# Reallocation of PSUM banks in the dense path among window-count units, count-by-y products and the tail, with the product schedule that follows from it

A Trainium2 kernel in raw Bass, reviewed for correctness before it was run.

## The reference

~~~python
import numpy as np
import jax
import jax.numpy as jnp
def _softmax(x, axis=-1):
    return jax.nn.softmax(x, axis=axis)
def _gelu(x):
    return jax.nn.gelu(x, approximate=True)
def _silu(x):
    return jax.nn.silu(x)
def _sigmoid(x):
    return jax.nn.sigmoid(x)
def _layernorm(x, axis=-1, eps=1e-05):
    m = jnp.mean(x, axis=axis, keepdims=True)
    v = jnp.var(x, axis=axis, keepdims=True)
    return (x - m) / jnp.sqrt(v + eps)
def _scatter_add(tgt, idx, src, axis=0):
    return tgt.at[idx].add(src)
def _segment_sum(src, seg, n):
    return jax.ops.segment_sum(src, seg, n)
kernel_name = 'mk_gnn_preln_d2_gnn_r8_128614'
def setup_inputs(seed: int=0):
    np.random.seed(seed)
    _w = jnp.asarray
    def _rec_inputs():
        import jax
        import jax.numpy as jnp
        _gk = jax.random.key(seed)
        x = -0.0005121 + 1.001 * jax.random.normal(jax.random.fold_in(_gk, 1), (12500, 64), jnp.float32)
        src = jax.random.randint(jax.random.fold_in(_gk, 2), (400000,), 0, 12500, jnp.int32)
        dst = jax.random.randint(jax.random.fold_in(_gk, 3), (400000,), 0, 12500, jnp.int32)
        _o = jnp.argsort(dst, stable=True)
        src = src[_o]
        dst = dst[_o]
        edge_attr_16 = 0.000196303 + 1.00016 * jax.random.normal(jax.random.fold_in(_gk, 12), (400000, 16), jnp.float32)
        edge_type_16 = jax.random.randint(jax.random.fold_in(_gk, 14), (400000,), 0, 16, jnp.int32)
        return (x, src, dst, edge_attr_16, edge_type_16)
    x, src, dst, edge_attr_16, edge_type_16 = _rec_inputs()
    def _L0_gnn_setup():
        import jax, jax.numpy as jnp
        import numpy as np
        N_NODES = 6250
        N_EDGES = 100000
        D_IN = 64
        D_OUT = 64
        NUM_RELS = 16
        key = jax.random.key(seed)
        k1, k2, k3, k4, k5 = jax.random.split(key, 5)
        feat = jax.random.normal(k1, (N_NODES, D_IN), dtype=jnp.float32)
        weight = jax.random.normal(k2, (NUM_RELS, D_IN, D_OUT), dtype=jnp.float32) * 0.05
        src = jax.random.randint(k3, (N_EDGES,), 0, N_NODES, dtype=jnp.int32)
        dst = jax.random.randint(k4, (N_EDGES,), 0, N_NODES, dtype=jnp.int32)
        etypes = jax.random.randint(k5, (N_EDGES,), 0, NUM_RELS, dtype=jnp.int32)
        return {'feat': feat, 'weight': weight, 'src': src, 'dst': dst, 'etypes': etypes}
    _L0_gnn_all = _L0_gnn_setup()
    _L0_gnn_in = {k: v for k, v in _L0_gnn_all.items() if k in ('weight',)}
    del _L0_gnn_all
    def _L1_gnn_setup():
        import jax, jax.numpy as jnp
        import numpy as np
        N_NODES = 12500
        N_EDGES = 200000
        IN_CH = 64
        OUT_CH = 64
        EDGE_DIM = 16
        key = jax.random.key(seed)
        ks = jax.random.split(key, 8)
        x = jax.random.normal(ks[0], (N_NODES, IN_CH), dtype=jnp.float32)
        edge_index = jax.random.randint(ks[1], (2, N_EDGES), 0, N_NODES, dtype=jnp.int64)
        edge_attr = jax.random.normal(ks[2], (N_EDGES, EDGE_DIM), dtype=jnp.float32)
        W_l = jax.random.normal(ks[3], (IN_CH, OUT_CH), dtype=jnp.float32) / np.sqrt(IN_CH)
        b_l = jnp.zeros((OUT_CH,), dtype=jnp.float32)
        W_r = jax.random.normal(ks[4], (IN_CH, OUT_CH), dtype=jnp.float32) / np.sqrt(IN_CH)
        W_e = jax.random.normal(ks[5], (EDGE_DIM, OUT_CH), dtype=jnp.float32) / np.sqrt(EDGE_DIM)
        b_e = jax.random.normal(ks[6], (OUT_CH,), dtype=jnp.float32) * 0.01
        return {'x': x, 'edge_index': edge_index, 'edge_attr': edge_attr, 'W_l': W_l, 'b_l': b_l, 'W_r': W_r, 'W_e': W_e, 'b_e': b_e}
    _L1_gnn_all = _L1_gnn_setup()
    _L1_gnn_in = {k: v for k, v in _L1_gnn_all.items() if k in ('W_l', 'b_l', 'W_r', 'W_e', 'b_e')}
    del _L1_gnn_all
    return {'x': x, 'src': src, 'dst': dst, 'edge_attr_16': edge_attr_16, 'edge_type_16': edge_type_16, 'L0_gnn_weight': _L0_gnn_in['weight'], 'L1_gnn_W_l': _L1_gnn_in['W_l'], 'L1_gnn_b_l': _L1_gnn_in['b_l'], 'L1_gnn_W_r': _L1_gnn_in['W_r'], 'L1_gnn_W_e': _L1_gnn_in['W_e'], 'L1_gnn_b_e': _L1_gnn_in['b_e']}
def reference(x, src, dst, edge_attr_16, edge_type_16, L0_gnn_weight, L1_gnn_W_l, L1_gnn_b_l, L1_gnn_W_r, L1_gnn_W_e, L1_gnn_b_e):
    import jax
    import jax.numpy as jnp
    def _L0_gnn_ref(feat, weight, src, dst, etypes):
        import jax, jax.numpy as jnp
        import numpy as np
        N_NODES = 6250
        N_EDGES = 100000
        D_IN = 64
        D_OUT = 64
        NUM_RELS = 16
        num_rels = weight.shape[0]
        h_src = feat[src]
        msg = jnp.zeros((h_src.shape[0], weight.shape[2]), dtype=feat.dtype)
        for r in range(num_rels):
            mask = etypes == r
            msg = msg + h_src * mask[:, None].astype(feat.dtype) @ weight[r]
        out = jax.ops.segment_sum(msg, dst, num_segments=feat.shape[0])
        return out
    def _L1_gnn_ref(x, edge_index, edge_attr, W_l, b_l, W_r, W_e, b_e):
        import jax, jax.numpy as jnp
        import numpy as np
        N_NODES = 12500
        N_EDGES = 200000
        IN_CH = 64
        OUT_CH = 64
        EDGE_DIM = 16
        N = x.shape[0]
        row, col = (edge_index[0], edge_index[1])
        x_j = x[row]
        agg = jax.ops.segment_sum(x_j, col, num_segments=N)
        cnt = jax.ops.segment_sum(jnp.ones((row.shape[0],), x.dtype), col, num_segments=N)
        mean = agg / jnp.maximum(cnt, 1.0)[:, None]
        out = mean @ W_l + b_l + x @ W_r
        e = edge_attr @ W_e + b_e
        out = out + jnp.zeros_like(out).at[col].set(e)
        return out
    edge_index = jnp.stack([src, dst])
    h = jnp.maximum(_layernorm(x, axis=-1), 0.0)
    x = x + _L0_gnn_ref(h, L0_gnn_weight, src, dst, edge_type_16)
    h = jnp.maximum(_layernorm(x, axis=-1), 0.0)
    x = x + _L1_gnn_ref(h, edge_index, edge_attr_16, L1_gnn_W_l, L1_gnn_b_l, L1_gnn_W_r, L1_gnn_W_e, L1_gnn_b_e)
    return x
_drawn_inputs = setup_inputs
def setup_inputs(seed=0):
    import zlib
    import numpy as np
    out = dict(_drawn_inputs(seed))
    spreads = {'L1_gnn_b_l': (0.0, 0.1)}
    factors = {'L1_gnn_b_e': 8.0}
    for name, (base, spread) in spreads.items():
        noise = np.random.default_rng([zlib.crc32(name.encode()), seed]).standard_normal(out[name].shape)
        drawn = base * np.exp(spread * noise) if base else spread * noise
        out[name] = jnp.asarray(drawn.astype(out[name].dtype))
    for name, factor in factors.items():
        out[name] = (out[name] * factor).astype(out[name].dtype)
    return out
~~~

## The kernel before

This version passed the check below.

Parts that the change does not touch are left out, as marked.

~~~python
from contextlib import ExitStack
import concourse.bass as bass
from concourse import mybir
ALU = mybir.AluOpType
ACT = mybir.ActivationFunctionType
AX = mybir.AxisListType.X
F32 = mybir.dt.float32
I32 = mybir.dt.int32
U32 = mybir.dt.uint32
BF16 = mybir.dt.bfloat16
P = 128
G = 5
NG = 5
K = G * NG
WIN = 128
TB = 7
EPS = 1e-5
WD = 2
GRAIN = 16
WU = 2
WINS = 16
def gnn_two_layers(nc, x, src, dst, edge_attr, edge_type, w_rel, w_l, b_l, w_r, w_e, b_e, out):
    N, D = x.shape
    E = src.shape[0]
    R = w_rel.shape[0]
    A = edge_attr.shape[1]
    S = E // (P * K)
    NT = -(-N // P)
    NN = NT * P
    FULL = N // P
    PART = N - FULL * P
    WB = P // WD
    UB = WB // WU
    NP = NT // 2
    HW = NT * WD
    RUNS = E // GRAIN
    NODE_BITS = (N - 1).bit_length()
    MAXRUN = RUNS - P // GRAIN
    AHEAD = 3
    RUNS_AT, KEY_STEPS = 16, 9
    RING, UNIT_BANKS = WINS // WU, (2, 3, 4)
    SLOTS = S * NG
    UNITS = (NT + 2) * UB
    BANK_TILES = 4
    NB = NT // TB
    CNT = D
    M0 = D + 1 + A
    HALF = R * D // 2
    assert S * P * K == E and NB * TB == NT and NB % 2 == 0 and HALF == 512
    assert FULL == NT - 1 and S <= P and WIN == P and NT % 2 == 0 and WD == 2 and 2 * NODE_BITS < 32
    FP, FR = 125, RUNS // 125
    HC = 5
    assert FP * FR == RUNS and FR % (2 * HC) == 0
    HOLD = TB * P
    ROOM = HOLD + 3 * P
    DRIFT = P
    PER = N // S
    assert PER * S == N
    ready = [min(S, -(-(HOLD * (n + 1) + DRIFT) // PER)) for n in range(NB)]
    batch_of = [min(n for n in range(NB) if s < ready[n]) for s in range(S)]
    shift_at = [ready[n] * NG + 1 for n in range(NB)]
    def unit_slot(b, u):
        return ((b + 2) * UB + u) * SLOTS // UNITS
    units_at = [[(b, u) for b in range(-2, NT) for u in range(UB) if unit_slot(b, u) == c] for c in range(SLOTS)]
    full_at = [unit_slot(b, UB - 1) for b in range(NT)]
    turn_at = [unit_slot(2 * m - 1, UB - 1) - 1 for m in range(NP)]
    runs_at = [NG] + [unit_slot(2 * m - 2, RUNS_AT) for m in range(1, NP)]
    taken = set(turn_at) | {c + 1 for c in turn_at}
    mid_at = []
    for n in range(NB):
        def free_from(c, more):
            while any(c + i in taken for i in range(more + 1)):
                c += 1
            return c
        at = {"x1a": free_from(shift_at[n] + 1, 1)}
        at["x1b"] = free_from(at["x1a"] + 2, 1)
        at["sq"] = at["x1b"] + 2
        at["std"] = at["sq"] + 1
        at["norm"] = at["std"] + 1
        at["h"] = at["norm"] + 1
        at["hTa"] = free_from(at["h"] + 1, 1)
        at["hTb"] = free_from(at["hTa"] + 2, 1)
        at["pend"] = at["hTb"] + 2
        at["basea"] = free_from(at["hTb"] + 2, 2)
        at["baseb"] = free_from(at["basea"] + 3, 2)
        at["split"] = at["baseb"] + 3
        at["done"] = at["split"] + 2
        mid_at.append(at)
    bank_uses = sorted([(turn_at[m], "turn", m) for m in range(NP)]
                       + [(mid_at[n][k], k, n) for n in range(NB) for k in ("x1a", "x1b", "hTa", "hTb", "basea", "baseb")])
    bank_use = {(k, i): order for order, (c, k, i) in enumerate(bank_uses)}
    LAST = mid_at[NB - 1]["done"]
    early = [sum(mid_at[n]["done"] <= full_at[b] + 1 for n in range(NB)) for b in range(NT)]
    first_early = min(b for b in range(NT) if early[b])
    assert all(early[b] for b in range(first_early, NT)) and max(early) < NB
    EACH, MOST_TILES, ROOM_TILES, STORE_SLOTS, LOAD_SLOTS = 26, 28, TB, 4, 3
    ROOMS, ROOM_SB = 6, -(-ROOM_TILES * P // K)
    HEAD, HEAD_WHOLE = 5, 3
    done = [0] * NT
    mults = []
    mults_at = [[] for c in range(LAST)]
    early_mult = {}
    for c in range(LAST):
        left = EACH
        while left:
            if not mults or mults[-1]["at"] == mults[-1]["t1"]:
                if len(mults) >= 2 and mults[-2]["end"] + 2 > c:
                    break
                b = first_early + len(early_mult)
                if b < NT and c > full_at[b]:
                    mults.append({"b": b, "t0": 0, "at": 0, "t1": early[b] * TB, "early": True})
                    early_mult[b] = len(mults) - 1
                else:
                    known = sum(mid_at[n]["done"] <= c for n in range(NB)) * TB
                    least = 3 * TB if c < SLOTS - 65 else 2 * TB if c < SLOTS - 20 else TB
                    can = [b for b in range(HEAD_WHOLE, NT) if c >= full_at[b] + STORE_SLOTS + LOAD_SLOTS
                           and c > mid_at[b // TB]["split"] and (b < first_early or b in early_mult)
                           and known - done[b] >= least]
                    if not can or not ROOM_SB * NG + LOAD_SLOTS <= c < SLOTS - AHEAD - 2:
                        break
                    b = max(can, key=lambda b: (min(known - done[b], MOST_TILES), -b))
                    mults.append({"b": b, "t0": done[b], "at": done[b], "t1": min(known, done[b] + MOST_TILES),
                                  "early": False})
            m = mults[-1]
            n = min(left, m["t1"] - m["at"])
            mults_at[c].append((len(mults) - 1, m["at"], m["at"] + n))
            left -= n
            m["at"] += n
            if m["at"] == m["t1"]:
                m["end"] = c
                done[m["b"]] = m["t1"]
    for b, k in early_mult.items():
        assert full_at[b] < mults[k]["end"] <= full_at[b] + 6 and mults[k]["end"] + 1 < mid_at[b // TB]["pend"]
    late_mults = [k for k, m in enumerate(mults) if not m["early"]]
    late_pieces = [(k, t) for k in late_mults for t in range(mults[k]["t0"], mults[k]["t1"], ROOM_TILES)]
    late_piece = {piece: i for i, piece in enumerate(late_pieces)}
    late_load_at = [[] for c in range(SLOTS)]
    for c in range(LAST):
        for k, t0, t1 in mults_at[c]:
            for t in range(t0, t1):
                if (k, t) in late_piece:
                    late_load_at[c - LOAD_SLOTS].append(late_piece[k, t])
    PIECE = NT // 2
    LATE = (NB - 1) * TB
    cuts = [[c for c in (done[b], PIECE, LATE if b < HEAD else NT) if c >= done[b]] for b in range(NT)]
    pieces = [(b, t0, t1) for b in range(HEAD) for t0, t1 in zip(cuts[b], cuts[b][1:]) if t0 < t1]
    N_HEAD = len(pieces)
    pieces += [(b, LATE, NT) for b in range(HEAD)]
    pieces += [(b, t0, t1) for b in range(HEAD, NT) for t0, t1 in zip(cuts[b], cuts[b][1:]) if t0 < t1]
    last_piece = [max(i for i, piece in enumerate(pieces) if piece[0] == b) for b in range(NT)]
    PLACES, WORK_PLACES, TAIL_BANKS = 7, 3, (2, 3, 4, 0, 1)
    table0 = nc.dram_tensor("rel_table", (NN * R, D), F32, kind="Internal").ap()
    table1 = nc.dram_tensor("y_table", (NN, D), F32, kind="Internal").ap()
    ends = nc.dram_tensor("edge_ends", (E,), I32, kind="Internal").ap()
    runs = nc.dram_tensor("edge_runs", (RUNS, P), I32, kind="Internal").ap()
    counts = [nc.dram_tensor(f"counts{h}", (NT // 2 * P, NT * P), BF16, kind="Internal").ap() for h in range(2)]
    with ExitStack() as ctx:
        def sb(name, shape, dt=F32):
            return ctx.enter_context(nc.sbuf_tensor(name, shape, dt))
        def sem(name):
            return ctx.enter_context(nc.semaphore(name))
        SUMC = NN + WIN
        arena = sb("arena", [P, 2 * SUMC + 3 * NT * D // 2])
        sum0, sum1, work = arena[:, 0:SUMC], arena[:, SUMC:2 * SUMC], arena[:, 2 * SUMC:]
        x_sb = sb("x_sb", [P, NT, D])
        idx, rel, last = (work[:, i * S * K:(i + 1) * S * K].rearrange("p (s k) -> p s k", k=K) for i in range(3))
        idx = idx.bitcast(I32)
        packed = rel.bitcast(I32)
        y3 = work[:, :].bitcast(BF16).rearrange("p (t c) -> p t c", t=NT)
        msg = sb("msg", [P, K, M0])
        onehot = sb("onehot", [P, K, WIN])
        attr = sb("attr", [P, K, A])
        istage = sb("istage", [P, K], I32)
        iota_i = sb("iota_i", [P, WIN], I32)
        iota_c = sb("iota_c", [P, 1], I32)
        iota = sb("iota", [P, WIN])
        iota_w = sb("iota_w", [P, WIN])
# ... lines 178 to 193 left out
        WIN_F = (P + HW) // 2
        MID = 3 * TB * D
        IN_BATCH = 11
# ... lines 197 to 241 left out
        y3d = arena[:, o:o + NT * 3 * D // 2].bitcast(BF16).rearrange("p (t c) -> p t c", t=NT)
        pend = arena[:, o:o + NT * 3 * D // 2].rearrange("p (t c) -> p t c", t=NT)[:, :, 0:D]
        o += NT * 3 * D // 2
        IN_ARENA = WINS - IN_BATCH
        assert o + IN_ARENA * WIN_F <= 2 * SUMC
        wins = [arena[:, o + i * WIN_F:o + (i + 1) * WIN_F].bitcast(BF16) for i in range(IN_ARENA)]
        wins += [batch[:, MID + i * WIN_F:MID + (i + 1) * WIN_F].bitcast(BF16) for i in range(IN_BATCH)]
# ... lines 249 to 251 left out
        red2 = wrel_flat[:, P:2 * P].rearrange("p (b d) -> p b d", b=2)
        places = [work[:, i * PIECE * P // 2:(i + 1) * PIECE * P // 2].bitcast(BF16) for i in range(WORK_PLACES)]
        places += [cblk_f[:, h, i * PIECE * P:(i + 1) * PIECE * P] for h in range(2) for i in range(2)]
        ps = ctx.enter_context(nc.psum_tensor("ps", [P, 8, 512], F32))
# ... lines 256 to 301 left out
        NSTEPS = 6
        NORM = ["sum", "cen", "sq", "var", "std", "rstd", "norm"]
        FA = family("table", NORM + ["hT", "relu", "rows", "actout", "dveout"])
        FB = family("mid", NORM + ["cols", "sumT", "x1", "cnt", "inv", "h", "hT", "back", "sign", "bias", "base",
                                   "y", "yhi", "xbase", "res1", "ymid", "ylow", "bank", "evicted", "mean", "pend"])
        FC = family("fin", ["cols1", "turned", "mean", "res"])
        FK = family("keys", ["staged", "own"])
        FU = family("unit", ["onehots", "done", "out"])
        FE = family("mult", ["done", "parts", "piece", "res"])
        roomed = [sem(f"roomed{q}") for q in range(ROOMS)]
        FT = family("tail", ["piece"])
        got_runs = sem("got_runs")
        cstored = [sem(f"cstored{h}") for h in range(2)]
        cloaded = [sem(f"cloaded{q}") for q in range(PLACES)]
        tstored = [sem(f"tstored{b}") for b in range(TB)]
        ystored = [sem(f"ystored{b}") for b in range(2)]
        LY = [family(f"ly{n}", ["free", "staged", "oh", "win", "acc", "attr", "attr_used"]) for n in range(2)]
# ... lines 319 to 324 left out
        MOST = S * -(-N // WIN)
# ... lines 326 to 366 left out
            eng.wait_ge(FB["evicted"], bank_use[kind, i] + 1)
        def has_pend(n):
            return (n + 1) * TB > first_early
        def pends(n):
            return sum(has_pend(i) for i in range(n + 1))
        def half_tiles(h):
            return (0, BANK_TILES) if h == "a" else (BANK_TILES, TB)
        def sum_cols(n, r0, r1, t0, t1):
            return sums2[n % 2][r0:r1, t0 * P:t1 * P]
        def bank_cols(r, t0, t1, c0, c1):
            return ps[0:r, 7, :].rearrange("p (t c) -> p t c", c=P)[:, 0:t1 - t0, c0:c1]
        def slots(v, s, g):
            return v[:, bass.ds(s, 1), g * G:g * G + G].rearrange("p s k -> p (s k)")
        def tiles(v, n):
            return v[:, bass.ds(n * TB, TB), :]
        def node_cols(v, r0, r1, n):
            return v[r0:r1, bass.ds(n * TB * P, TB * P)].rearrange("r (t p) -> r t p", p=P)
        def tile_cols(b, h, c):
            return ps[:, 4 * b + 2 * h:4 * b + 2 * h + 2, :].rearrange("p q c -> p (q c)")[:, 0:TB * P].rearrange(
                "p (t c) -> p t c", c=P)[:, :, 0:c]
        def spread(v):
            return v.unsqueeze(2).broadcast_to([P, TB, D])
        def unit_cols(b, u):
            q = UNIT_BANKS[(b * UB + u) % len(UNIT_BANKS)]
            return ps[:, q, :].rearrange("p (w c) -> p w c", w=WU)[:, :, 0:HW]
        def mult_bank(k):
            return ps[:, 5 + k % 2, 0:3 * D]
        def room_read(eng, i):
            k, t = late_pieces[i]
            if t + ROOM_TILES >= mults[k]["t1"]:
                eng.wait_ge(FE["done"], k + 1)
            else:
                eng.wait_ge(FE["piece"], i + 1 - sum(j < k for j in late_mults))
        def tail_bank(b):
            return ps[:, TAIL_BANKS[b % len(TAIL_BANKS)], 0:3 * D]
        def gather_group(pool, ly, got, table, t, g):
            pool.wait_ge(ly["staged"], t * NG + (g + 1))
            pool.nop(nofuse=True)
            for k in range(g * G, g * G + G):
                pool.indirect_dma_start(
                    msg[:, k, 0:D], None, table,
                    bass.IndirectOffsetOnAxis(ap=istage[:, k:k + 1].bitcast(U32), axis=0)).then_inc(got[g], 16)
        def product_group(pe, ly, got, rows, t, g, bank=0, attr_by_act=False):
            pe.wait_ge(got[g], (t + 1) * (16 * G))
            pe.wait_ge(ly["oh"], t * NG + (g + 1))
            if attr_by_act:
                pe.wait_ge(ly["attr_used"], t * NG + (g + 2))
            for k in range(g * G, g * G + G):
                mm = pe.matmul(ps[0:rows, bank, 0:WIN], msg[:, k, 0:rows], onehot[:, k, :],
                               start=(k == 0), stop=(k == K - 1))
            mm.then_inc(ly["free"], 1)
        def stage_group(ly, s, t, g, eng, copy):
            eng.wait_ge(ly["free"], t * NG + (g + 1))
            copy(istage[:, g * G:g * G + G], slots(idx, s, g)).then_inc(ly["staged"], 1)
        def window_group(dve, ly, rows, s, t, g, attr_by_act=False):
            dve.wait_ge(ly["free"], t * NG + (g + 1))
            if rows > D and not attr_by_act:
                if g == 0:
                    dve.wait_ge(ly["attr"], (t + 1) * 16)
# ... lines 426 to 450 left out
        FIND_STEPS, MARK_STEPS, BEFORE_STEPS = 9, 7, 2
# ... lines 452 to 540 left out
        def norm_step(dve, f, n, h, k):
# ... lines 542 to 545 left out
            if k == 1:
                dve.wait_ge(f["sum"], n + 1)
                if f is FB and n_from(n, 2):
                    dve.wait_ge(ystored[h], (n - h) * 8)
                nc.vector.scalar_tensor_tensor(out=cen[:, h], in0=spread(stat[:, h, 0, :]), scalar=-1.0 / D, in1=xin,
                                               op0=ALU.mult, op1=ALU.add).then_inc(f["cen"], 1)
            if k == 2:
                dve.wait_ge(f["cen"], n + 1)
                if f is FB and n_from(n, 2):
                    dve.wait_ge(f["hT"], n - 1)
                nc.vector.tensor_tensor(sqr[:, h], cen[:, h], cen[:, h], ALU.mult).then_inc(f["sq"], 1)
# ... lines 557 to 562 left out
            if k == 5:
                dve.wait_ge(f["rstd"], n + 1)
                if f is FA and n_from(n, 2):
                    dve.wait_ge(f["hT"], n - 1)
                if f is FA:
# ... lines 568 to 631 left out
        def _(sp):
# ... lines 633 to 664 left out
            def load_piece(i):
                b, t0, t1 = pieces[i]
                if i < WORK_PLACES:
                    sp.wait_ge(got[0][NG - 1], S * 16 * G)
                    sp.wait_ge(LY[0]["attr_used"], SLOTS + 1)
                    sp.wait_ge(LY[0]["oh"], SLOTS)
                    room_read(sp, len(late_pieces) - 1)
                elif i < PLACES:
                    h = (i - WORK_PLACES) // 2
                    sp.wait_ge(cstored[h], NT // 2 * 16)
                    sp.wait_ge(FE["done"], early_mult[NT - 2 + h] + 1)
                else:
                    sp.wait_ge(FT["piece"], i - PLACES + 1)
                sp.dma_start(places[i % PLACES][:, 0:(t1 - t0) * P],
                             counts_of(b, t0, t1)).then_inc(cloaded[i % PLACES], 16)
            def load_room(i):
                k, t0 = late_pieces[i]
                b, t1 = mults[k]["b"], min(t0 + ROOM_TILES, mults[k]["t1"])
                sp.wait_ge(cstored[b % 2], stores_of(b) + 16)
                if i < ROOMS:
# ... lines 685 to 691 left out
            with sp.If(dense > 0):
                for c in range(-NG, SLOTS):
                    if c % NG == 1 and c // NG + 1 < S:
                        load_attr(c // NG + 1, c // NG + 1)
                    if c in full_at:
                        store_counts(full_at.index(c))
                    if c >= 0:
                        for i in late_load_at[c]:
                            load_room(i)
                    if c == SLOTS - AHEAD:
                        for i in range(WORK_PLACES):
                            load_piece(i)
                for i in range(WORK_PLACES, len(pieces)):
                    load_piece(i)
            with sp.Else():
# ... lines 707 to 717 left out
        def _(act):
# ... lines 719 to 738 left out
            def take_rows(m, q, n, h):
                for t in range(TB):
                    if n_from(m, 0):
# ... lines 742 to 744 left out
                        nc.scalar.copy(tbuf[:, t, 0], ps[:, 4 + 2 * ((q + t) % 2), :]).then_inc(FA["actout"], 1)
                    if t == 3 and before_end(n, 1):
                        deviation(act, FA, n + 1, 1 - h)
            deviation(act, FA, 0, 0)
# ... lines 749 to 754 left out
            def write_unit(b, u):
                h = b % 2
                if u == 0 and b >= 2:
                    act.wait_ge(cstored[h], stores_of(b))
                    if b - 2 >= first_early:
                        act.wait_ge(FE["done"], early_mult[b - 2] + 1)
                act.wait_ge(FU["done"], b * UB + (u + 1))
                nc.scalar.copy(
                    cblk[:, h, :, u * WU * WD:(u + 1) * WU * WD].rearrange("p t (w d) -> p w t d", d=WD),
                    unit_cols(b, u).rearrange("p w (t d) -> p w t d", d=WD)).then_inc(FU["out"], 1)
            def attr_group(s, g):
# ... lines 766 to 779 left out
            def take_y_half(n, half):
# ... lines 781 to 783 left out
                if has_pend(n):
                    act.wait_ge(FB["pend"], pends(n))
                nc.scalar.copy(mcen[:, t0:t1], bank_cols(P, t0, t1, D, 2 * D)).then_inc(FB["y"], 1)
                nc.scalar.copy(y3d[:, n * TB + t0:n * TB + t1, 0:D],
                               bank_cols(P, t0, t1, D, 2 * D)).then_inc(FB["y"], 1)
            def mid_slot(c):
                for n in range(NB):
                    at = mid_at[n]
                    if c == at["std"]:
                        act.wait_ge(FB["var"], n + 1)
# ... lines 794 to 803 left out
            with act.If(dense > 0):
                for b in range(TB):
                    act.wait_ge(tstored[b], 16 * NB)
                for c in range(AHEAD):
                    attr_group(0, c)
                for c in range(LAST):
                    s, g = (c + AHEAD) // NG, (c + AHEAD) % NG
                    if s < S:
# ... lines 812 to 814 left out
                    if c < SLOTS:
                        for b, u in units_at[c]:
                            if b >= 0:
                                write_unit(b, u)
                    if s < S and g == 0:
                        attr_group(s, g)
                for j in range(NB - 1):
# ... lines 822 to 862 left out
        def _(pe):
            def hist_step(c, q, first=False, end=False):
                pe.wait_ge(s_hoh, c + 1)
                for k in range(HC):
                    mm = pe.matmul(ps[:, 7, 0:NP], hoh[:, q, k, 0:P], hoh[:, q, k, P:P + NP],
                                   start=(k == 0 and first), stop=(k == HC - 1 and end))
                mm.then_inc(s_hmm, 1)
            HS = FR // HC
# ... lines 871 to 875 left out
            hist_step(HS - 2, 0)
            hist_step(HS - 1, 1, end=True)
            pe.wait_ge(s_hist, 1)
            pe.matmul(ps[0:NP, 6, 0:P], hist[:, :], ones[:, :], start=True, stop=True).then_inc(s_tot, 1)
# ... lines 880 to 920 left out
            def count_unit(b, u):
                pe.wait_ge(FU["onehots"], b * UB + (u + 1))
                if b * UB + u >= len(UNIT_BANKS):
                    pe.wait_ge(FU["out"], b * UB + u - len(UNIT_BANKS) + 1)
                for w in range(WU):
                    i = u % RING * WU + w
                    mm = pe.matmul(unit_cols(b, u)[:, w, :], oh_lo[i], oh_hi[i], start=True, stop=True)
                mm.then_inc(FU["done"], 1)
# ... lines 929 to 934 left out
            def mid_slot(c):
                for n in range(NB):
                    for half in "ab":
                        t0, t1 = half_tiles(half)
                        if c == mid_at[n]["x1" + half]:
                            pe.wait_ge(s_add, summed(n))
                            bank_free(pe, "x1" + half, n)
# ... lines 942 to 944 left out
                                                  sum_cols(n, 0, M0, t, t + 1), ident[0:M0, 0:M0])
                            mm.then_inc(FB["bank"], 1)
                        if c == mid_at[n]["hT" + half]:
                            pe.wait_ge(FB["h"], n + 1)
                            bank_free(pe, "hT" + half, n)
                            pe.nop(nofuse=True)
                            for t in range(t0, t1):
                                mm = pe.transpose(bank_cols(D, t0, t1, 0, P)[:, t - t0, :], msqr[:, t, :], ident[:, :])
                            mm.then_inc(FB["bank"], 1)
                        if c == mid_at[n]["base" + half]:
                            bank_free(pe, "base" + half, n)
                            bank_evicted(pe, "hT" + half, n)
                            pe.wait_ge(FB["sign"], 2 * n + ("ab".index(half) + 1))
                            pe.nop(nofuse=True)
                            for t in range(t0, t1):
                                mm = pe.matmul(bank_cols(P, t0, t1, 0, P)[:, t - t0, :], sum_cols(n, 0, M0, t, t + 1),
                                               wcomb[0:M0].rearrange("f q d -> f (q d)"), start=True, stop=True)
                            mm.then_inc(FB["bank"], 1)
            def mult_slot(c):
                for k, ta, tb in mults_at[c]:
                    m = mults[k]
                    b = m["b"]
                    if ta == m["t0"]:
                        pe.wait_ge(FB["ylow"], m["t1"] // TB)
                        if m["early"]:
                            pe.wait_ge(FU["out"], (b + 1) * UB)
                        if k >= 2:
                            pe.wait_ge(FE["parts"], k - 1)
                    for t in range(ta, tb):
                        if m["early"]:
                            weights = cblk[:, b % 2, t, :]
                        else:
                            q = (t - m["t0"]) % ROOM_TILES
                            i = late_piece[k, t - q]
                            if q == 0:
                                pe.wait_ge(roomed[i % ROOMS], (i // ROOMS + 1) * 16)
                            weights = rooms[i % ROOMS][:, q, :]
                        mm = pe.matmul(mult_bank(k), weights, y3d[:, t, :], start=(t == m["t0"]), stop=(t == m["t1"] - 1))
                        if t == m["t1"] - 1:
                            mm.then_inc(FE["done"], 1)
                        elif not m["early"] and q == ROOM_TILES - 1:
                            mm.then_inc(FE["piece"], 1)
            def tail_matmul(i, t):
                b, t0, t1 = pieces[i]
                if t == done[b]:
                    pe.wait_ge(FU["out"], NT * UB)
                    pe.wait_ge(s_add, added(S - 1) + 1)
                    if b >= len(TAIL_BANKS):
                        pe.wait_ge(FC["mean"], b - len(TAIL_BANKS) + 1)
                if t == t0:
                    pe.wait_ge(cloaded[i % PLACES], (i // PLACES + 1) * 16)
                    pe.wait_ge(FB["ylow"], -(-t1 // TB))
                mm = pe.matmul(tail_bank(b), places[i % PLACES].rearrange("p (t n) -> p t n", n=P)[:, t - t0, :],
                               y3d[:, t, :], start=(t == done[b]), stop=(t == NT - 1))
                if t == t1 - 1:
                    mm.then_inc(FT["piece"], 1)
            with pe.If(dense > 0):
                head = [(i, t) for i in range(N_HEAD) for t in range(*pieces[i][1:])]
                each = -(-len(head) // (LAST - SLOTS - 2))
                for c in range(LAST):
                    if c in turn_at:
                        turn_keys(turn_at.index(c))
                    mid_slot(c)
                    if c < SLOTS:
                        for b, u in units_at[c]:
                            if b >= 0:
                                count_unit(b, u)
                    mult_slot(c)
                    if c < SLOTS:
                        s = c // NG
                        if c % NG == 0 and s >= 2:
                            pe.wait_ge(s_add, added(s - 2) + 1)
                        product_group(pe, LY[0], got[0], M0, s, c % NG, s % 2, attr_by_act=True)
                    if c >= SLOTS + 2:
                        for i, t in head[(c - SLOTS - 2) * each:(c - SLOTS - 1) * each]:
                            tail_matmul(i, t)
                pe.wait_ge(FB["ylow"], NB)
                for i in range(N_HEAD, len(pieces)):
                    for t in range(*pieces[i][1:]):
                        tail_matmul(i, t)
# ... lines 1025 to 1062 left out
        def _(dve):
# ... lines 1064 to 1142 left out
            def take_rows(m, q, n, h):
                k = 0
                for t in range(TB):
                    if before_end(n, 1) and t != 4:
                        norm_step(dve, FA, n + 1, 1 - h, k)
                        k += 1
# ... lines 1149 to 1167 left out
            def make_keys(m, k):
# ... lines 1169 to 1194 left out
                ins.then_inc(FK["own"], 1)
                if k == KEY_STEPS - 1 and m + 1 < NP:
                    stage_runs(m + 1)
            def take_keys(m):
# ... lines 1199 to 1204 left out
            def unit_onehots(b, u):
                if b >= 1 or u >= RING:
                    dve.wait_ge(FU["done"], b * UB + u - RING + 1)
                for w in range(WU):
                    c, i = b % 2 * WB + u * WU + w, u % RING * WU + w
                    nc.vector.tensor_scalar(oh_lo[i], iota_h[:, 0:P], kcol[:, 1, c:c + 1], None, ALU.is_equal)
                    ins = nc.vector.tensor_scalar(oh_hi[i], iota_h[:, :], kcol[:, 0, c:c + 1], None, ALU.is_equal)
# ... lines 1212 to 1265 left out
            def add_pend(n):
# ... lines 1267 to 1270 left out
                dve.wait_ge(FB["bias"], n + 1)
                dve.wait_ge(FE["parts"], early_mult[b1 - 1] + 1)
                nc.vector.tensor_tensor(part, pend[:, b0:b1, :], inv_cnt[:, b0:b1].unsqueeze(2).broadcast_to(
                    [P, b1 - b0, D]), ALU.mult).then_inc(FB["mean"], 1)
                dve.wait_ge(FB["mean"], pends(n))
                xt = x_sb[:, b0:b1, :]
                nc.vector.tensor_tensor(xt, xt, part, ALU.add).then_inc(FB["pend"], 1)
            def base_half(n, half):
                t0, t1 = half_tiles(half)
# ... lines 1280 to 1282 left out
                if has_pend(n):
                    dve.wait_ge(FB["pend"], pends(n))
                xt = x_sb[:, n * TB + t0:n * TB + t1, :]
                nc.vector.tensor_tensor(xt, xt, bank_cols(P, t0, t1, 0, D), ALU.add).then_inc(FB["evicted"], 1)
            def split_first(n):
                part = y3d[:, n * TB:(n + 1) * TB, :]
                dve.wait_ge(FB["y"], 4 * n + 4)
                if has_pend(n):
                    dve.wait_ge(FB["pend"], pends(n))
                else:
                    dve.wait_ge(FB["h"], n + 1)
# ... lines 1294 to 1301 left out
            def mid_slot(c):
                for n in range(NB):
                    at = mid_at[n]
                    if c == shift_at[n] and n < NB - 1:
                        shift_sums(n)
                    for half in "ab":
# ... lines 1308 to 1313 left out
                    if c == at["norm"]:
                        scale(n)
                    if c == at["pend"] and has_pend(n):
                        add_pend(n)
                    for half in "ab":
# ... lines 1319 to 1324 left out
            def mult_result(k):
                m = mults[k]
                b = m["b"]
                dve.wait_ge(FE["done"], k + 1)
                three = mult_bank(k).rearrange("p (q d) -> p d q", q=3)
                if m["early"]:
                    nc.vector.tensor_reduce(pend[:, b, :], three, AX, ALU.add).then_inc(FE["parts"], 1)
                    return
                i = late_mults.index(k)
                if i >= 2:
                    dve.wait_ge(FE["res"], i - 1)
                nc.vector.tensor_reduce(red2[:, i % 2], three, AX, ALU.add).then_inc(FE["parts"], 1)
                dve.wait_ge(FE["parts"], k + 1)
                bank_evicted(dve, "baseb", b // TB)
                xt = x_sb[:, b, :]
                nc.vector.scalar_tensor_tensor(out=xt, in0=red2[:, i % 2], scalar=inv_cnt[:, b:b + 1], in1=xt,
                                               op0=ALU.mult, op1=ALU.add).then_inc(FE["res"], 1)
            def tail_result(b):
                dve.wait_ge(FT["piece"], last_piece[b] + 1)
# ... lines 1344 to 1351 left out
            dve.wait_ge(s_edges, 3)
            dve.wait_ge(s_rowno, 2)
            with dve.If(dense > 0):
                for b in range(TB):
                    dve.wait_ge(tstored[b], 16 * NB)
                stage_runs(0)
                nc.vector.memset(sums2[0][0:M0, :], 0.0).then_inc(s_add, 1)
                dve.wait_ge(s_ones, 1)
                for c in range(AHEAD):
                    window_group(dve, LY[0], M0, 0, 0, c, attr_by_act=True)
                for c in range(LAST):
                    if c % NG == 1 and NG < c <= SLOTS + 1:
                        add_superblock(c // NG - 1)
                    mid_slot(c)
                    s, g = (c + AHEAD) // NG, (c + AHEAD) % NG
                    if s < S:
                        window_group(dve, LY[0], M0, s, s, g, attr_by_act=True)
                    if c < SLOTS:
                        for b, u in units_at[c]:
                            if b >= 0:
                                unit_onehots(b, u)
                            if u % 2 == 0 and u // 2 < KEY_STEPS and b % 2 == 1 and b + 1 < NT:
                                make_keys((b + 1) // 2, u // 2)
                            if u == UB - 1 and b % 2 == 1 and b + 1 < NT:
                                take_keys((b + 1) // 2)
                    for k, m in enumerate(mults):
                        if c == m["end"] + 1:
                            mult_result(k)
                bank_evicted(dve, "baseb", NB - 1)
                dve.wait_ge(FB["ylow"], NB)
                dve.wait_ge(FE["res"], len(late_mults))
                for b in range(NT):
                    tail_result(b)
            with dve.Else():
                for b in range(TB):
                    dve.wait_ge(tstored[b], 16 * NB)
                dve.wait_ge(s_ones, 1)
                find_last(dve)
                mark_last(dve)
                nc.vector.memset(sum1[:, :], 0.0).then_inc(LY[1]["acc"], 1)
                windows(dve, LY[0], sum0, M0)
                n_steps = dve.value_load(steps[0:1, S - 1:S, 1], min_val=1, max_val=MOST)
                dve.wait_ge(LY[0]["acc"], n_steps + 1)
                dve.sem_inc(s_end, 1)
                def split_y(n, h, k):
                    part = y3[:, bass.ds(n * TB, TB), :]
                    if k == 0:
                        dve.wait_ge(FB["y"], n + 1)
                        dve.wait_ge(FB["yhi"], n + 1)
                        nc.vector.tensor_tensor(tiles(x_sb, n), tiles(x_sb, n), tile_cols(0, h, P)[:, :, 0:D],
                                                ALU.add).then_inc(FB["xbase"], 1)
                    if k == 1:
                        nc.vector.tensor_tensor(hb[:, h], cen[:, h], part[:, :, 0:D], ALU.subtract).then_inc(FB["res1"], 1)
# ... lines 1405 to 1411 left out
                def mid_batch(n, h):
# ... lines 1413 to 1420 left out
                    for k in range(NSTEPS):
                        norm_step(dve, FB, n, h, k)
                        if n_from(n, 1) and k == 4:
                            split_y(n - 1, 1 - h, 0)
                            split_y(n - 1, 1 - h, 1)
                        if n_from(n, 1) and k == 5:
                            split_y(n - 1, 1 - h, 2)
                            split_y(n - 1, 1 - h, 3)
# ... lines 1429 to 1460 left out
def kernel(**inputs):
# ... lines 1462 to 1468 left out
    for name in names:
        a = np.ascontiguousarray(inputs[name])
        arrays[f"in_{name}"] = a
        args.append(nc.dram_tensor(f"in_{name}", a.shape, mybir.dt.from_np(a.dtype), kind="ExternalInput").ap())
    out = nc.dram_tensor("out_x", inputs["x"].shape, F32, kind="ExternalOutput").ap()
# ... lines 1474 to 1477 left out
~~~

## The change

The products of the edge-count matrix with y alternated between two PSUM banks, so a new product often had to wait until VectorE had reduced the one two before it. The change takes bank 4 from the count units, which keep banks 2 and 3, and gives the products a ring of three banks (4, 5, 6). The planner, the PE wait on `FE["parts"]` and the result slot are written in terms of `SUM_BANKS` and `TAKEN`. The tail's banks are reordered so that bank 4 comes last, behind a wait for all product results.

~~~diff
--- before.py
+++ after.py
@@ -37,9 +37,9 @@
     NODE_BITS = (N - 1).bit_length()
     MAXRUN = RUNS - P // GRAIN
     AHEAD = 3
     RUNS_AT, KEY_STEPS = 16, 9
-    RING, UNIT_BANKS = WINS // WU, (2, 3, 4)
+    RING, UNIT_BANKS = WINS // WU, (2, 3)
     SLOTS = S * NG
     UNITS = (NT + 2) * UB
     BANK_TILES = 4
     NB = NT // TB
@@ -95,17 +95,18 @@
     assert all(early[b] for b in range(first_early, NT)) and max(early) < NB
     EACH, MOST_TILES, ROOM_TILES, STORE_SLOTS, LOAD_SLOTS = 26, 28, TB, 4, 3
     ROOMS, ROOM_SB = 6, -(-ROOM_TILES * P // K)
     HEAD, HEAD_WHOLE = 5, 3
+    SUM_BANKS, TAKEN = (4, 5, 6), 2
     done = [0] * NT
     mults = []
     mults_at = [[] for c in range(LAST)]
     early_mult = {}
     for c in range(LAST):
         left = EACH
         while left:
             if not mults or mults[-1]["at"] == mults[-1]["t1"]:
-                if len(mults) >= 2 and mults[-2]["end"] + 2 > c:
+                if len(mults) >= len(SUM_BANKS) and mults[-len(SUM_BANKS)]["end"] + TAKEN > c:
                     break
                 b = first_early + len(early_mult)
                 if b < NT and c > full_at[b]:
                     mults.append({"b": b, "t0": 0, "at": 0, "t1": early[b] * TB, "early": True})
@@ -129,9 +130,10 @@
             if m["at"] == m["t1"]:
                 m["end"] = c
                 done[m["b"]] = m["t1"]
     for b, k in early_mult.items():
-        assert full_at[b] < mults[k]["end"] <= full_at[b] + 6 and mults[k]["end"] + 1 < mid_at[b // TB]["pend"]
+        assert full_at[b] < mults[k]["end"] <= full_at[b] + 6 and mults[k]["end"] + TAKEN - 1 < mid_at[b // TB]["pend"]
+    assert all(m["end"] + TAKEN - 1 < LAST for m in mults)
     late_mults = [k for k, m in enumerate(mults) if not m["early"]]
     late_pieces = [(k, t) for k in late_mults for t in range(mults[k]["t0"], mults[k]["t1"], ROOM_TILES)]
     late_piece = {piece: i for i, piece in enumerate(late_pieces)}
     late_load_at = [[] for c in range(SLOTS)]
@@ -147,9 +149,9 @@
     N_HEAD = len(pieces)
     pieces += [(b, LATE, NT) for b in range(HEAD)]
     pieces += [(b, t0, t1) for b in range(HEAD, NT) for t0, t1 in zip(cuts[b], cuts[b][1:]) if t0 < t1]
     last_piece = [max(i for i, piece in enumerate(pieces) if piece[0] == b) for b in range(NT)]
-    PLACES, WORK_PLACES, TAIL_BANKS = 7, 3, (2, 3, 4, 0, 1)
+    PLACES, WORK_PLACES, TAIL_BANKS = 7, 3, (2, 3, 0, 1, 4)
     table0 = nc.dram_tensor("rel_table", (NN * R, D), F32, kind="Internal").ap()
     table1 = nc.dram_tensor("y_table", (NN, D), F32, kind="Internal").ap()
     ends = nc.dram_tensor("edge_ends", (E,), I32, kind="Internal").ap()
     runs = nc.dram_tensor("edge_runs", (RUNS, P), I32, kind="Internal").ap()
@@ -389,9 +391,9 @@
         def unit_cols(b, u):
             q = UNIT_BANKS[(b * UB + u) % len(UNIT_BANKS)]
             return ps[:, q, :].rearrange("p (w c) -> p w c", w=WU)[:, :, 0:HW]
         def mult_bank(k):
-            return ps[:, 5 + k % 2, 0:3 * D]
+            return ps[:, SUM_BANKS[k % len(SUM_BANKS)], 0:3 * D]
         def room_read(eng, i):
             k, t = late_pieces[i]
             if t + ROOM_TILES >= mults[k]["t1"]:
                 eng.wait_ge(FE["done"], k + 1)
@@ -967,10 +969,10 @@
                     if ta == m["t0"]:
                         pe.wait_ge(FB["ylow"], m["t1"] // TB)
                         if m["early"]:
                             pe.wait_ge(FU["out"], (b + 1) * UB)
-                        if k >= 2:
-                            pe.wait_ge(FE["parts"], k - 1)
+                        if k >= len(SUM_BANKS):
+                            pe.wait_ge(FE["parts"], k - len(SUM_BANKS) + 1)
                     for t in range(ta, tb):
                         if m["early"]:
                             weights = cblk[:, b % 2, t, :]
                         else:
@@ -988,8 +990,10 @@
                 b, t0, t1 = pieces[i]
                 if t == done[b]:
                     pe.wait_ge(FU["out"], NT * UB)
                     pe.wait_ge(s_add, added(S - 1) + 1)
+                    if TAIL_BANKS[b % len(TAIL_BANKS)] in SUM_BANKS:
+                        pe.wait_ge(FE["parts"], len(mults))
                     if b >= len(TAIL_BANKS):
                         pe.wait_ge(FC["mean"], b - len(TAIL_BANKS) + 1)
                 if t == t0:
                     pe.wait_ge(cloaded[i % PLACES], (i // PLACES + 1) * 16)
@@ -1374,9 +1378,9 @@
                                 make_keys((b + 1) // 2, u // 2)
                             if u == UB - 1 and b % 2 == 1 and b + 1 < NT:
                                 take_keys((b + 1) // 2)
                     for k, m in enumerate(mults):
-                        if c == m["end"] + 1:
+                        if c == m["end"] + TAKEN - 1:
                             mult_result(k)
                 bank_evicted(dve, "baseb", NB - 1)
                 dve.wait_ge(FB["ylow"], NB)
                 dve.wait_ge(FE["res"], len(late_mults))
~~~

## The check

The check is the build for the chip, then a run in the instruction-level simulator with its race detector on. The run must end, and the outputs must be finite and agree with the reference within bounds. The ways it can end:

A. it passes
B. a data race: two accesses to the same memory (SBUF, PSUM or DRAM) that nothing orders, a PSUM bank conflict among them
C. a semaphore race: a wait that different increments can meet, or an increment or clear that is not ordered with a wait and can change what the wait sees
D. deadlock or hang: instructions wait on each other for ever, whether the build finds the cycle, the simulator stops, or the run times out
E. NaN or inf turns up in an output or on the way
F. wrong values: finite, but they differ from the reference by more than the check allows
G. a read of memory that was never written or still holds another tile's data, or an access out of bounds
H. the build refuses the kernel: no space, an operand or instruction that the hardware rules do not allow, or a check of the builder such as low-precision accumulation
I. the chip stops the program with an error

## The review, before the run

Sizes: S=125, SLOTS=625, NT=98, UB=32, NB=14, about 5.12 units per slot. `shift_at[13]`=626, and with no taken slots after it `LAST`=647.

**Product banks 4/5/6.** PE writes them and VectorE reads them in `mult_result`. Every result increments `FE["parts"]` exactly once, early or late, in order of k. Product k reuses the bank of k-3, and `pe.wait_ge(FE["parts"], k - len(SUM_BANKS) + 1)` asks for k-2 results, which are 0..k-3. The planner starts k only when `mults[-3]["end"] + 2 <= c`, so VectorE's result sits at slot c-1 or earlier. No cycle and no overlap.

**First use of bank 4.** The table phase used it through ScalarE. PE still executes the unit waits that guarded it before, and product 0 comes after them in program order. Each product's first matmul has `start`.

**Unit banks 2/3.** Unit j waits for `FU["out"]` ≥ j-1, so units 0..j-2 have been copied out. That is the last user of bank j%2.

**Doubtful place: two unit banks against the reuse of `cblk`.** PE issues a slot's units before its products. ScalarE's `write_unit(b, 0)` waits for `early_mult[b - 2]`. With two banks, unit (b,2) needs (b,0) copied out. If that early product ended in the slot that holds (b,0) to (b,2), PE would wait for itself.
- For b%4==0 that slot holds exactly three units of b and lies at `full_at[b-2]+6`, so the assertion's `+ 6` no longer excludes the deadlock.
- For b%4==1 the slot holds only two units of b. For the other residues it lies at +7.
- The real ends matter. Once `c > full_at[b]`, an early product has priority, so at most one late product of 28 tiles is still running. Its worst split is 1+26+1.
- The bank rule also blocks no later than `full_at+1`. The start is therefore at most `full_at+2`, with at least 25 tiles of budget left.
- The longest early product has 91 tiles: 25+26+26+14 ends at `full_at+5`.
- Example: b-2=94 has 84 tiles and `full_at`=606, so it ends by 611, while unit (96,0) is in slot 612. One slot of margin remains.

**Rooms.** All late pieces are 7 tiles. At 26 tiles per slot, the last tile of piece i-6 lies 36 tiles before piece i, hence at least one slot earlier. SP, three slots ahead, can block only on PE slot p+2. The attr load that ScalarE needs by then has been issued, or its group stands after the units (`g == 0`). Count stores have about six slots of slack.

**Tail.**
- Banks 2 and 3 are covered by `FU["out"]` ≥ NT*UB; 0 and 1 by the last `s_add`.
- Bank 4 (b=4, 9, …) waits for `FE["parts"]` ≥ `len(mults)`. This wait can be reached inside the slot loop, so it must come after the last product is issued.
- Block 4 starts after at least three quarters of the head list, about slot 641 or later. The last early product (b=97, `full_at`=624) ends by 630 and is reduced by 631. No late product starts after 619. Safe.

**Results.** `red2` is guarded by `FE["res"]`. Consecutive late products of one b would need a large backlog. Demand stays near or under 26 tiles per slot, so that does not arise, and the `FE["parts"]` wait lies between them anyway. `pend` is written by `full_at+6`, before `add_pend`.

**Assertions.** Ends lie far below LAST=647, and the `pend` inequality keeps its margin. Shapes, dtypes and SBUF placement are unchanged. Regrouping the fp32 partial sums is harmless.

Least trust: `count_unit` with two banks against ScalarE's wait on `early_mult[b - 2]`.

A 86%, B 4%, C 1%, D 5%, E 0.5%, F 1.5%, G 0.5%, H 1%, I 0.5%.

Forecast: A.

## The result

The version passed the check. It also gave the right result on a Trainium2 chip.

## An earlier try

An earlier version of this change deadlocked:

~~~text
DeadlockException: Deadlock detected!
simulate(): machine quiescent with 15 timeline(s) still parked — deadlock:
  core 0 I-13515: parked on SemWait { wait: SyncWait { sync_type: semaphore, id: 192, ant_name: Some("mult_done"), wait_mode: sem_ge_imm, wait_value: Some(252), wait_reg: None }, receive_overhead_ns: 0 }
  core 0 I-24637: parked on SemWait { wait: SyncWait { sync_type: semaphore, id: 158, ant_name: Some("mid_var"), wait_mode: sem_ge_imm, wait_value: Some(14), wait_reg: None }, receive_overhead_ns: 8 }
  core 0 I-24639: parked on DeviceAcquire { device: Engine { engine: Activation, component: WAIT_STAGE }, role: OTHER, parts: DeviceParts { mask: 65535, mode: 0 } }
  core 0 I-24641: parked on DeviceAcquire { device: Engine { engine: Activation, component: WAIT_STAGE }, role: OTHER, parts: DeviceParts { mask: 65535, mode: 0 } }
  core 0 I-24642: parked on DeviceAcquire { device: Engine { engine: Activation, component: WAIT_STAGE }, role: OTHER, parts: DeviceParts { mask: 65535, mode: 0 } }
  core 0 I-24644: parked on DeviceAcquire { device: Engine { engine: Activation, component: WAIT_STAGE }, role: OTHER, parts: DeviceParts { mask: 65535, mode: 0 } }
[cut]
~~~

From that version to this one:

~~~diff
--- before.py
+++ after.py
@@ -985,19 +985,20 @@
                         if t == m["t1"] - 1:
                             mm.then_inc(FE["done"], 1)
                         elif not m["early"] and q == ROOM_TILES - 1:
                             mm.then_inc(FE["piece"], 1)
             def tail_matmul(i, t):
                 b, t0, t1 = pieces[i]
                 if t == done[b]:
                     pe.wait_ge(FU["out"], NT * UB)
                     pe.wait_ge(s_add, added(S - 1) + 1)
-                    pe.wait_ge(FE["parts"], len(mults))
+                    if TAIL_BANKS[b % len(TAIL_BANKS)] in SUM_BANKS:
+                        pe.wait_ge(FE["parts"], len(mults))
                     if b >= len(TAIL_BANKS):
                         pe.wait_ge(FC["mean"], b - len(TAIL_BANKS) + 1)
                 if t == t0:
                     pe.wait_ge(cloaded[i % PLACES], (i // PLACES + 1) * 16)
                     pe.wait_ge(FB["ylow"], -(-t1 // TB))
                 mm = pe.matmul(tail_bank(b), places[i % PLACES].rearrange("p (t n) -> p t n", n=P)[:, t - t0, :],
                                y3d[:, t, :], start=(t == done[b]), stop=(t == NT - 1))
                 if t == t1 - 1:
                     mm.then_inc(FT["piece"], 1)
~~~

## Which parts matter

Each of these was run through the same check:

- the change without its part at lines 41 to 41 (from `RING, UNIT_BANKS = WINS // WU, (2, 3, 4)`) of the kernel before: failed with a data race ("PsumBankConflict: PSUM bank conflict (core 0): PE WRITE(ps) and the earlier Activation READ(ps) both use PSUM bank 4, partitions 0-31, and nothing orders them: the earlier instruction is Activation instruction #928 and engine PE is only synchronized with Activation instructions through #926. Two engines may not access one 2048-byte PSUM bank within the same 32-partition quadrant at the same time, reads included and whether or not their bytes overlap (here partitions 0-127 on Activation and 0-127 on PE): the bank is one single-ported RAM per partition and")
- the change without its part at lines 971 to 972 (from `if k >= 2:`) of the kernel before: passed the check
- the change without its part at lines 992 to 1378 (from `if b >= len(TAIL_BANKS):`) of the kernel before: passed the check

## Why

**What decides it.** The version passed in the simulator. Three runs with a part left out and one earlier try show which lines carry the weight.

**Units must leave bank 4.** Products now use `SUM_BANKS, TAKEN = (4, 5, 6), 2`, and units use `RING, UNIT_BANKS = WINS // WU, (2, 3)`. Units are copied out by ScalarE (`write_unit`), and products are waited on through VectorE's `FE["parts"]`. The product ring's wait therefore says nothing about a unit copy in the same bank. With the old unit tuple kept, the run failed: "PE WRITE(ps) and the earlier Activation READ(ps) both use PSUM bank 4". Within banks 2 and 3, unit j waits for `FU["out"]` ≥ j-1, so the last user of its bank has been copied out.

**The product ring.** `pe.wait_ge(FE["parts"], k - len(SUM_BANKS) + 1)` asks for k-2 results, which are products 0..k-3. Product k-3 is the last user of the bank. The old wait, `k - 1` from k = 2 on, asks for one result more. The run that kept it passed, so the looser wait lets products overlap more but is not needed for a right result. A count one lower would leave the bank's last reader unordered by this line (not run).

**The tail wait and the slot loop.** The earlier try had `pe.wait_ge(FE["parts"], len(mults))` before the first tile of every tail block. Block 0's first tile is issued at c = SLOTS + 2 = 627, after `mult_slot(627)`.

The product of b = 97 cannot start before slot 625, because `full_at[97]` = 624. It has 91 tiles, since `mid_at[12]["done"]` is 612 and 13 batches are done by slot 625. At 26 per slot it needs four slots, so it ends at 628 or later.

In PE's code order the waiter (block 0, slot 627) thus stands before the instruction that completes that product. `mult_result` on VectorE waits for `FE["done"]` before it raises `FE["parts"]`. PE waits for VectorE, and VectorE waits for a matmul behind PE's own wait. The message fits: one instruction is parked on `mult_done` at 252, and another on `mid_var` at 14, the count of the last batch. The `mult_done` entry names no engine, and both `mult_result` on VectorE and `load_piece` on SP wait on that semaphore. PE's own entry is not in the part printed.

**Why the final form is free of it.** The wait is now under `if TAIL_BANKS[b % len(TAIL_BANKS)] in SUM_BANKS:`. With `(2, 3, 0, 1, 4)` its first user is block 4. Blocks 0 to 2 have 91 head tiles each and block 4 at most 91, so block 4 starts after at least three quarters of the head list. That is about slot 641 of 647, and the last product has ended by about 630. Banks 2 and 3 rest on `FU["out"]`, and banks 0 and 1 on `s_add`.

**The tail wait is not the only order.** The version without it (and without the renaming of `+ 1` to `TAKEN - 1`, which is the same number) passed. A likely substitute is the last batch. PE waits for `FB["h"]` ≥ 14 at slot 635, and VectorE's `scale` for that batch is at slot 633, after the last result. What raises `FB["h"]` lies in lines left out, so this chain is not proved.

**Not settled.** No run isolates the two-bank unit ring against ScalarE's wait on `early_mult[b - 2]`. The pass shows that it does not lock with this schedule; the margin of one slot is counted, not measured. The planner's change and the old order of the tail's banks were not tried alone. No run shows whether the change saves time.

## On a chip

A simulator pass leaves open whether every PSUM access is really kept apart on silicon, where a collision is not arbitrated but gives an error status and wrong data, as the Trainium skill's page "PSUM — Partial Sum Buffer" states. Here the chip run gave the right result, which agrees with the ordering read from the code; nothing shown says how fast it ran.

## The review in hindsight

The forecast was right. The step that decided the tail was: "This wait can be reached inside the slot loop, so it must come after the last product is issued." The review then placed block 4 at about slot 641 and the last product's result by 631. That is the very condition the earlier try broke by putting the same wait before block 0 at slot 627.

The split of bank 4 between units and products was also handled, by naming the wait for each ring separately; the run with the old unit tuple confirms that with these waits the rings must be disjoint.

One step is right, but its wait turned out not to be the only order. Under "Tail" the review lists `FE["parts"]` ≥ `len(mults)` as what covers bank 4. The run without that wait passed, so some other wait orders those accesses as well. PE's `FB["h"]` wait for the last batch, printed in `mid_slot`, is a candidate, not a proved one.

The place named as least trusted, `count_unit` against `early_mult[b - 2]`, did not lock. Its one-slot margin remains a hand count.

## What to carry to other kernels

When a PSUM bank moves from one ring to another, check that the old ring has given it up: one ring's wait need not order the other ring's readers, and here the overlap was a race between PE and ScalarE. When a wait for "all results" is added to an in-order engine's stream, find the last instruction on that same engine that those results need, and place the two in code order with slot numbers; if the wait comes first, it is a deadlock. Restricting such a wait to the users that share the resource, as here, still leaves each of those places to be checked in the same way.
